# A change to a kernel

A Trainium2 kernel in raw Bass. Each change is traced through the code before it is run; then its result is given, and at the end why.

## The kernel

This version passes the check below. Parts that the changes do not touch are left out, as marked.

~~~python
import math
from contextlib import ExitStack, contextmanager
import concourse.bass as bass
from concourse import mybir
ALU = mybir.AluOpType
ACT = mybir.ActivationFunctionType
F32 = mybir.dt.float32
I32 = mybir.dt.int32
R32 = mybir.dt.float32r
AX_X = mybir.AxisListType.X
P = 128
BATCH = 32
SEQ = 64
DIM = 256
KC = DIM // P
TOKENS = BATCH * SEQ
TILES = TOKENS // P
# ... lines 18 to 32 left out
        def sb(name, shape, dt=F32):
            return ctx.enter_context(nc.sbuf_tensor(unique(name), shape, dt))
        def ps(name, shape, dt=F32):
            return ctx.enter_context(nc.psum_tensor(unique(name), shape, dt))
        def sem(name):
            s = nc.alloc_semaphore(unique(name))
            sems.append(s)
            return s
# ... lines 41 to 47 left out
    def __init__(self, eng, sem, base=0):
        self.eng, self.sem, self.base, self.n = eng, sem, base, 0
# ... lines 50 to 54 left out
    nc.tensor.matmul(dst, lhs[0], rhs[1], start=start, stop=False)
    nc.tensor.matmul(dst, lhs[1], rhs[0], start=False, stop=False)
    return nc.tensor.matmul(dst, lhs[0], rhs[0], start=False, stop=stop)
def keep_busy(nc, dst, operand, n):
    for _ in range(n):
        nc.tensor.matmul(dst, operand, operand, start=True, stop=True)
# ... lines 61 to 70 left out
        def sb(name, shape, dt=F32):
            return ctx.enter_context(nc.sbuf_tensor(unique(name), shape, dt))
        sems = []
        def sem(name):
            s = nc.alloc_semaphore(unique(name))
            sems.append(s)
            return s
# ... lines 78 to 83 left out
        self.s_w, self.s_b = sem("pj_w_loaded"), sem("pj_bias_loaded")
# ... lines 85 to 88 left out
class CrossWeights:
    NCT = 4
    def __init__(self, sb, sem, d, ctxT, wkv=None, bk=None, bv=None, ctx=None, wo=None, bo=None):
# ... lines 92 to 136 left out
    def prepare(self, pool):
        for u in range(2):
            pool.memset(self.V[u][:, :, :, :, :], 0.0).then_inc(self.s_set, 1)
        if self.OWN:
# ... lines 141 to 151 left out
            pool.tensor_copy(self.BVS[:, :, :], self.BV[:, :].unsqueeze(2).broadcast_to([P, KC, P])).then_inc(self.s_const, 1)
# ... lines 153 to 156 left out
class ClippedWeights:
    GB = 4
# ... lines 159 to 191 left out
    def prepare(self, pool):
# ... lines 193 to 218 left out
    def scales(self, dve, g):
# ... lines 220 to 222 left out
        if g >= 2:
            dve.wait_ge(self.s_norm, (g - 1) * self.GB)
# ... lines 225 to 227 left out
    def normalise(self, pool, b):
        g, t = b // self.GB, (b % self.GB) * 2
# ... lines 230 to 254 left out
        sp.dma_start(self.W1[:, :, :], rows_to_sbuf(d["L0_ffn_gW1T"])).then_inc(self.s_w, 16)
        sp.dma_start(self.B1[:, :], d["L0_ffn_gb1_col"]).then_inc(self.s_w, 16)
        sp.dma_start(self.W2S[:, :, :], rows_to_sbuf(d["L0_ffn_gW2T"])).then_inc(self.s_w, 16)
        sp.dma_start(self.B2S[:, :], row(d["L0_ffn_gb2"])).then_inc(self.s_w, 16)
class PositionWeights:
    E, DFF = 8, 1024
    def __init__(self, sb, sem, d):
# ... lines 262 to 270 stand in the diff
                "e p o -> p e o")).then_inc(self.s_w1, 16)
    def load2(self, sp, ob):
        sp.dma_start(self.W2N[:, :, :], self.d["L0_ffn_eW2T"][:, ob * P:(ob + 1) * P, :].rearrange("e p d -> p e d")).then_inc(self.s_w2, 16)
# ... lines 274 to 282 stand in the diff
            last = pool.tensor_copy(self.W1R[:, c, :, :], self.W1N[:, c, :, :].rearrange("p e o -> p o e"))
        last.then_inc(self.s_r1, 1)
    def reorder2(self, pool, ob):
        pool.wait_ge(self.s_w2, 16 * (ob + 1))
        pool.tensor_copy(self.W2R[:, :, :], self.W2N[:, :, :].rearrange("p e d -> p d e")).then_inc(self.s_r2, 1)
    def prepare(self, pool):
        self.reorder1(pool, 0)
# ... lines 290 to 310 left out
class HeadWeights:
# ... lines 312 to 322 left out
    def prepare(self, pool, c):
# ... lines 324 to 338 left out
    E = 8
# ... lines 340 to 357 left out
class QuantisedWeights:
# ... lines 359 to 371 left out
    def prepare(self, pool):
        for n, (src, dst) in enumerate(((self.WI[0], self.W[0]), (self.WI[1], self.W[1]), (self.WDI, self.WD))):
            pool.wait_ge(self.s_w[n], 16)
            pool.tensor_scalar(dst[:, :, :], src[:, :, :], 1.0 / 127.0, None, ALU.mult).then_inc(self.s_f, 1)
class ExpertWeights:
    E, F = 8, 512
    CAP = -(-2 * TOKENS * 5 // (8 * 4))
    def __init__(self, nc, sb, sem, d):
        self.d = d
        E, F, QT = self.E, self.F, self.CAP // P
        self.WG, self.OR, self.BE = sb("rt_w", [P, KC, E]), sb("rt_order", [P, E]), sb("rt_before", [P, P])
        self.BASE, self.SPARE = sb("rt_queue_starts", [P, E]), sb("rt_spare_rows", [P, 2 * TILES])
        self.G = sb("re_gate", [P, 2 * TILES])
# ... lines 385 to 390 left out
        self.xrows = nc.dram_tensor("expert_inputs", (TOKENS, DIM), F32, kind="Internal").ap()
        self.results = nc.dram_tensor("choice_results", (2 * TILES * P + self.E * self.CAP, DIM), F32, kind="Internal").ap()
# ... lines 393 to 408 left out
    def gather(self, pool, e):
        QT = self.CAP // P
# ... lines 411 to 420 left out
class GroupNorm:
# ... lines 422 to 424 left out
    def __init__(self, sb, sem, X, XNT, ident, ST, twice=False, affine=None, residual=False):
        self.X, self.XNT, self.ident, self.ST = X, XNT, ident, ST
# ... lines 427 to 432 left out
        self.shift, self.gain, self.back = sb("gn_shift", [P, TILES]), sb("gn_gain", [P, TILES]), sb("gn_back", [P, TILES])
# ... lines 434 to 437 left out
        self.s_n, self.s_back, self.s_f, self.s_out = sem("rows_normed"), sem("norm_added_back"), sem("norm_flipped"), sem("norm_stored")
# ... lines 439 to 456 left out
    def refine(self, eng, g):
        t = slice(g * self.GROUP, (g + 1) * self.GROUP)
        half, root, step, mean = self.half[:, t, :], self.root[:, t, :], self.step[:, t, :], self.MV[:, t, 0]
        shift, gain, back = self.shift[:, t], self.gain[:, t], self.back[:, t]
# ... lines 461 to 489 left out
        dst = dst.rearrange("p (c k n) -> p c k n", c=KC, k=2)
# ... lines 491 to 506 left out
def layernorm_transposed(nc, X, XNT, ident, ST, twice=False, affine=None, residual=False, rows=None, by_position=False, fresh=False,
                         loads=(), prepare=None, logits=None):
    NU = TILES // 2
    with stage(nc) as (sb, ps, sem):
# ... lines 511 to 524 left out
        with nc.Block() as block:
# ... lines 526 to 591 left out
            def _(act):
# ... lines 593 to 604 left out
                for u in range(NU):
                    act.wait_ge(s_flip, u + 1)
                    cols = slice(2 * u * P, (2 * u + 2) * P)
                    got = flip[u % 4][:, :, :, :]
# ... lines 609 to 618 left out
def project_transposed(nc, XNT, dst, held, chunks, aside=None):
    TC = 512
    NT = TOKENS // TC
    with stage(nc) as (sb, ps, sem):
        W, B, s_w, s_b = held.W, held.B, held.s_w, held.s_b
# ... lines 624 to 629 left out
        jobs = [(t, m) for t in range(NT) for m in range(chunks)]
# ... lines 631 to 705 left out
def cross_attention(nc, X, ST, QT, ident, ones, held, norm, mask=None, loads=(), ahead=None):
    OWN = held.OWN
    NB = BATCH
    WAYS = 4 if OWN else 2
    GR, NR = KC, 4
    FILLS = []
# ... lines 712 to 718 left out
    PLACE = {f: n for n, f in enumerate(FILLS)}
    with stage(nc) as (sb, ps, sem):
# ... lines 721 to 731 left out
        AT = [sb("ca_attendedT", [P, GR, P]) for _ in range(2)]
# ... lines 733 to 761 left out
        s_rb, s_ri, s_rt, s_o, s_at = sem("inv_sums_spread"), sem("inv_sums_ready"), sem("inv_sumsT_ready"), sem("attended"), sem("attendedT_ready")
        NW = 16 * (6 if OWN else 2)
        with nc.Block() as block:
# ... lines 765 to 845 left out
            def _(pe):
                def claim(f):
                    pe.wait_ge(s_empty, PLACE[f])
# ... lines 849 to 1014 left out
            def _(dve):
# ... lines 1016 to 1036 left out
                def attended(b):
                    dve.wait_ge(s_o, b + 1)
                    at = AT[b // 2 % 2][:, :, (b % 2) * SEQ:(b % 2 + 1) * SEQ]
# ... lines 1040 to 1087 left out
def clipped_cross_attention(nc, X, ST, XNT, QT, ident, ones, held, clip):
    NB, M, D = BATCH, 8, 64
    INNER = HEADS * D
    GB = 4
# ... lines 1092 to 1094 left out
    FILLS = [("K", 0, k) for k in range(4)]
# ... lines 1096 to 1099 left out
    PLACE = {f: n for n, f in enumerate(FILLS)}
# ... lines 1101 to 1106 left out
    with stage(nc) as (sb, ps, sem):
# ... lines 1108 to 1133 left out
        s_o, s_rd, s_at = sem("attended"), sem("inv_sums_ready"), sem("attended_scaled")
# ... lines 1135 to 1139 left out
        with nc.Block() as block:
# ... lines 1141 to 1175 left out
            def _(pe):
                def claim(f):
                    if turn(f) > 1:
                        pe.wait_ge(s_empty[bank(f)], turn(f) - 1)
                    return psA[bank(f)]
# ... lines 1181 to 1210 left out
                def scores(b, k):
# ... lines 1212 to 1221 left out
                    for m in range(M):
                        for j in range(2):
                            for h in range(2):
                                half, at = slice(h * D, (h + 1) * D), k * P + j * 64
# ... lines 1226 to 1392 left out
def linear_attention(nc, X, ST, XNT, ident, held, norm):
# ... lines 1394 to 1396 left out
    with stage(nc) as (sb, ps, sem):
# ... lines 1398 to 1406 left out
        A = sb("la_attended", [P, DIM])
        AT = sb("la_attendedT", [P, KC, P])
# ... lines 1409 to 1415 left out
        s_m, s_kv, s_o, s_d, s_a = sem("kv_summed"), sem("kv_ready"), sem("out_ready"), sem("dve_step"), sem("attended_ready")
        s_at, s_atc, s_y, s_x = sem("attended_flipped"), sem("attendedT_ready"), sem("out_projected"), sem("x_updated")
        with nc.Block() as block:
# ... lines 1419 to 1425 left out
            def _(pe):
# ... lines 1427 to 1446 left out
                def attend(i):
# ... lines 1448 to 1453 left out
                    last.then_inc(s_o, 1)
# ... lines 1455 to 1492 left out
            def _(act):
                def take(i):
                    if not is_first(i):
                        act.wait_ge(s_p, i)
                    nc.scalar.copy(XS[:, :, :], XNT[:, :, bass.ds(i * P, P)]).then_inc(s_xs, 1)
# ... lines 1498 to 1500 left out
                def result(i):
                    act.wait_ge(s_at, i + 1)
                    nc.scalar.copy(AT[:, :, :].rearrange("p a b -> p (a b)"), psT[:, 0:DIM]).then_inc(s_atc, 1)
# ... lines 1504 to 1522 left out
            def _(dve):
# ... lines 1524 to 1543 left out
                def divide(i):
                    link = Chain(dve, s_d, i * 2)
                    dve.wait_ge(s_o, i + 1)
# ... lines 1547 to 1549 left out
                    for g in range(2):
                        last = nc.vector.tensor_tensor(A[:, g * P:(g + 1) * P].rearrange("p (h d) -> p h d", h=8),
                                                       O[:, g, 0:P].rearrange("p (h d) -> p h d", h=8),
                                                       rden[:, g, :].unsqueeze(2).broadcast_to([P, 8, 16]), ALU.mult)
                    last.then_inc(s_a, 1)
                def update(i):
                    dve.wait_ge(s_y, i + 1)
                    x = X[:, bass.ds(i, 1), :]
                    nc.vector.tensor_tensor(x, psY[:, 0:DIM].unsqueeze(1), x, ALU.add).then_inc(s_x, 1)
# ... lines 1559 to 1571 left out
                dve.wait_ge(norm.s_back, TILES // 2)
                with dve.Fori(1, LAST) as i:
                    body(i)
                mask_sums(LAST)
                divide(LAST)
                update(LAST - 1)
                update(LAST)
def mixed_experts(nc, X, XNT, ident, ones, held, held_by_position):
    E, DFF, TC = 8, 1024, 512
    NT = TOKENS // TC
    with ExitStack() as outer:
# ... lines 1583 to 1594 stand in the diff
            psH = [ps("mg_psh", [P, 512]) for _ in range(2)]
            psG = ps("mg_psg", [P, 512])
            s_h, s_r, s_p = sem("hidden_projected"), sem("hidden_ready"), sem("batch_sums_ready")
            s_m, s_g, s_o = sem("mean_ready"), sem("gates_projected"), sem("gates_spread")
            jobs = [(m, t) for m in range(KC) for t in range(NT)]
            with nc.Block() as block:
                @block.gpsimd
                def _(pool):
                    held_by_position.prepare(pool)
                @block.tensor
                def _(pe):
                    pe.wait_ge(s_w, 64)
                    for n, (m, t) in enumerate(jobs):
# ... lines 1608 to 1614 left out
                    pe.wait_ge(s_o, 3)
# ... lines 1616 to 1621 left out
                def _(act):
                    act.wait_ge(s_w, 64)
                    for n, (m, t) in enumerate(jobs):
# ... lines 1625 to 1627 left out
                        nc.scalar.activation(hid[n % 2][:, :], psH[n % 2][:, :], ACT.Relu, bias=B1[:, m:m + 1]).then_inc(s_r, 1)
                @block.vector
                def _(dve):
                    SPC = TC // BATCH
                    nc.vector.tensor_reduce(FM[:, :], ident[:, :].rearrange("p (r o e) -> p o r e", r=4, o=4),
                                            mybir.AxisListType.XY, ALU.add).then_inc(s_o, 1)
                    dve.wait_ge(s_w, 64)
                    nc.vector.tensor_copy(W2[:, :, :].rearrange("p c (j e) -> p c j e", e=E),
                                          W2S[:, :, :].unsqueeze(2).broadcast_to([P, KC, P // E, E])).then_inc(s_o, 1)
                    nc.vector.tensor_copy(B2[:, :].rearrange("p (j e) -> p j e", e=E),
                                          B2S[:, :].unsqueeze(1).broadcast_to([1, P // E, E])).then_inc(s_o, 1)
                    for n, (m, t) in enumerate(jobs):
                        dve.wait_ge(s_r, n + 1)
                        nc.vector.tensor_reduce(HM[:, m, t * SPC:(t + 1) * SPC], hid[n % 2][:, :].rearrange("p (s b) -> p s b", b=BATCH),
                                                AX_X, ALU.add).then_inc(s_p, 1)
                    dve.wait_ge(s_p, len(jobs))
                    nc.vector.tensor_scalar(HA[:, :, :], HM[:, :, :], 1.0 / BATCH, None, ALU.mult).then_inc(s_m, 1)
                    dve.wait_ge(s_o, 3)
                    dve.wait_ge(s_g, 1)
                    G = psG[:, 0:SEQ]
# ... lines 1648 to 1655 stand in the diff
    OB = DFF // P
    NU = 4 * OB
# ... lines 1658 to 1679 stand in the diff
    with stage(nc) as (sb, ps, sem):
        EB1, EB2, W1R, W2R = held.EB1, held.EB2, held.W1R, held.W2R
        W1L, W2L = sb("mx_w1", [P, 8, DIM]), sb("mx_w2", [P, 16, P])
        MIXED = [sb("mx_mixed", [P, SEQ * P]) for _ in range(2)]
        HS_ = sb("mx_hidden", [P, 16, P])
        HT = sb("mx_hiddenT", [P, 16, P])
        Y = sb("mx_y", [P, 16, DIM])
        YX = MIXED[0][:, 0:TILES * DIM].rearrange("p (t n) -> p t n", n=DIM)
        PAIR = [ps("mx_mix_ps", [P, 2, 512]) for _ in range(3)]
        SM = [ps("mx_small_ps", [P, 512]) for _ in range(2)]
        s_b, s_r1, s_r2 = held.s_b, held.s_r1, held.s_r2
        s_mix, s_mix_act, s_mix_dve = sem("mixed"), sem("mixed_pair_emptied_by_act"), sem("mixed_pair_emptied_by_dve")
        s_small, s_small_act, s_small_dve = sem("small_job_done"), sem("small_emptied_by_act"), sem("small_emptied_by_dve")
        s_back, s_here, s_x = [sem(f"y_piece{n}_stored") for n in range(3)], [sem(f"y_by_token{h}_loaded") for h in range(2)], sem("x_updated")
        def mixed1(u):
# ... lines 1695 to 1711 stand in the diff
                def store(h, rows, piece):
# ... lines 1713 to 1722 stand in the diff
                    sp.wait_ge(s_r2, ob)
# ... lines 1724 to 1737 stand in the diff
                    ob, half, m = u // 4, u % 2, 4 * u + n
# ... lines 1739 to 1745 stand in the diff
                    for q in range(2):
                        for r in range(4):
                            rows = slice(32 * r, 32 * r + 32)
                            if u % 4 < 2:
                                w = W1L[rows, 4 * half + 2 * (n % 2) + q, (n // 2) * P:(n // 2 + 1) * P]
                            else:
                                w = W2L[rows, 8 * half + 2 * n + q, :]
                            last = nc.tensor.matmul(PAIR[(2 * m + r // 2) % 3][:, r % 2, q * 256:(q + 1) * 256], w,
                                                    GB[rows, :, :, :].rearrange("p k s o -> p (k s o)"), start=True, stop=True)
                    last.then_inc(s_mix, 1)
                def claim(j):
                    e = PLACE[j]
                    if e >= 2:
                        if SMALL[e - 2][0] in BY_ACT:
                            pe.wait_ge(s_small_act, emptied(BY_ACT, e - 2))
# ... lines 1761 to 1786 stand in the diff
                def apply2(u, n):
                    dst = claim(("Y", u, n))
                    if n == 0:
# ... lines 1790 to 1799 stand in the diff
                            last = nc.tensor.matmul(dst[32 * q:32 * q + 32, i * DH:(i + 1) * DH], HT[:, 4 * n + i, 32 * q:32 * q + 32],
                                                    mixed2(u)[:, s, :], start=not first, stop=(i == 3 or not first))
                    last.then_inc(s_small, 1)
                def turn1(ob, n):
                    dst = claim(("T1", ob, n))
                    pe.wait_ge(s_r1, ob + 1)
                    for i in range(4):
                        o = (2 * n + i // KC) * 16
                        last = nc.tensor.transpose(dst[:, i * P:(i + 1) * P], W1R[:, i % KC, o:o + 16, :].rearrange("p o e -> p (o e)"), ident[:, :])
                    last.then_inc(s_small, 1)
                def turn2(ob, n):
                    dst = claim(("T2", ob, n))
                    pe.wait_ge(s_r2, ob + 1)
# ... lines 1813 to 1815 left out
                    last.then_inc(s_small, 1)
                run = {"M": mix, "A": apply1, "F": flip, "Y": apply2, "T1": turn1, "T2": turn2}
                for n in range(NQ):
                    turn1(0, n)
                for n in range(NQ):
                    mix(0, n)
                pe.wait_ge(s_b, 128)
                for u in range(NU):
                    for kind, v, n in order(u):
                        run[kind](v, n)
            def part(u, n, r):
                if u % 4 < 2:
                    c, a = n // 2, n % 2
                    return mixed1(u)[:, c, :, :].rearrange("p s (a q r o) -> p a r q s o", a=2, q=2, r=4)[:, a, r]
                return mixed2(u)[:, :, :].rearrange("p s (n q r o) -> p n r q s o", n=4, q=2, r=4)[:, n, r]
            def bank(u, n, r):
                return PAIR[(2 * (4 * u + n) + r // 2) % 3][:, r % 2, :].rearrange("p (q s o) -> p q s o", q=2, o=4)
            @block.scalar
            def _(act):
                def mixed(u, n):
                    act.wait_ge(s_mix, 4 * u + n + 1)
                    for r in (0, 2):
                        nc.scalar.copy(part(u, n, r), bank(u, n, r)).then_inc(s_mix_act, 1)
# ... lines 1839 to 1846 stand in the diff
                    nc.scalar.copy(HT[:, 4 * n:4 * n + 4, :].rearrange("p a b -> p (a b)"), SM[e % 2][:, :]).then_inc(s_small_act, 1)
                def turned1(ob, n):
# ... lines 1849 to 1855 stand in the diff
                    mixed(0, n)
                for u in range(NU):
# ... lines 1858 to 1863 stand in the diff
                    dve.wait_ge(s_mix, 4 * u + n + 1)
                    for r in (1, 3):
                        nc.vector.tensor_copy(part(u, n, r), bank(u, n, r)).then_inc(s_mix_dve, 1)
                def result(u, n):
                    e = PLACE[("Y", u, n)]
                    dve.wait_ge(s_small, e + 1)
                    y = Y[:, 4 * n:4 * n + 4, u % 2 * DH:(u % 2 + 1) * DH]
                    got = SM[e % 2][:, :].rearrange("p (g n) -> p g n", n=DH)
                    if u // 4 == 0:
# ... lines 1873 to 1883 stand in the diff
                    for kind, v, n in order(u):
                        if kind in run:
                            run[kind](v, n)
                dve.wait_ge(s_here[0], 32)
                nc.vector.tensor_tensor(X[:, :, 0:DH], X[:, :, 0:DH], YX[:, :, 0:DH], ALU.add).then_inc(s_x, 1)
                dve.wait_ge(s_here[1], 64)
                nc.vector.tensor_tensor(X[:, 0:10, DH:DIM], X[:, 0:10, DH:DIM], YX[:, 0:10, DH:DIM], ALU.add).then_inc(s_x, 1)
                dve.wait_ge(s_x, 3)
            @block.gpsimd
            def _(pool):
                for ob in range(1, OB):
                    pool.wait_ge(s_small, PLACE[("T1", ob - 1, 3)] + 1)
                    held.reorder1(pool, ob)
                    pool.wait_ge(s_small, PLACE[("T2", ob - 1, 3)] + 1)
                    held.reorder2(pool, ob)
                pool.wait_ge(s_here[1], 64)
                nc.gpsimd.tensor_tensor(X[:, 10:TILES, DH:DIM], X[:, 10:TILES, DH:DIM], YX[:, 10:TILES, DH:DIM], ALU.add).then_inc(s_x, 1)
def first_maximum(nc, link, onehot, top, scratch, values, order, shape):
    link(nc.vector.tensor_reduce(top, values, AX_X, ALU.max))
    link(nc.vector.tensor_tensor(onehot, values, top.unsqueeze(2).broadcast_to(shape), ALU.is_equal))
    link(nc.vector.tensor_tensor(onehot, onehot, order.unsqueeze(1).broadcast_to(shape), ALU.mult))
    link(nc.vector.tensor_reduce(scratch, onehot, AX_X, ALU.max))
    link(nc.vector.tensor_tensor(onehot, onehot, scratch.unsqueeze(2).broadcast_to(shape), ALU.is_equal))
def route_tokens(nc, XN, ones, held):
    E, CAP = held.E, held.CAP
    CHOICES = 2 * TILES
    QT = CAP // P
    SLOTS = E * QT
    G, SLOT, TOKN, xrows, results = held.G, held.SLOT, held.TOKN, held.xrows, held.results
    WI, WO, WIS, WOS = held.WI, held.WO, held.WIS, held.WOS
    s_ih, s_il, s_oh, s_ol = held.s_ih, held.s_il, held.s_oh, held.s_ol
    with stage(nc) as (sb, ps, sem):
# ... lines 1916 to 1918 left out
        C = [P, CHOICES, E]
        L, PRB, P2 = sb("rt_logits", S), sb("rt_probs", S), sb("rt_probs_left", S)
        OH = sb("rt_onehot", [P, 2, TILES, E])
# ... lines 1922 to 1924 left out
        TOT, PLACE, KM, KB = sb("rt_totals", C), sb("rt_place", C), sb("rt_kept", C), sb("rt_kept_start", C)
# ... lines 1926 to 1931 left out
        A = sb("rt_in_lane", [P, CHOICES, P], R32)
        B = sb("rt_choice_by_slot_tile", [P, CHOICES, 2, SLOTS], R32)
# ... lines 1934 to 1939 left out
        s_eq, s_b, s_a, s_in, s_tok = sem("slot_tiles_matched"), sem("second_values_ready"), sem("lanes_matched"), sem("slots_summed"), sem("slots_ready")
        ZR = 8 * P
        GROUP = 8
        with nc.Block() as block:
# ... lines 1944 to 1963 left out
            def _(pe):
# ... lines 1965 to 1971 left out
                pe.wait_ge(s_b, 2)
# ... lines 1973 to 1978 left out
            def _(act):
                act.wait_ge(s_io, 1)
                nc.scalar.copy(IOTA[:, :], psN[:, 0:P]).then_inc(s_ct, 1)
                act.wait_ge(s_mx, 1)
                nc.scalar.activation(PRB[:, :, :], L[:, :, :], ACT.Exp).then_inc(s_e, 1)
                for c in range(KC):
                    act.wait_ge(held.s_wi, 16)
                    nc.scalar.copy(WIS[0][0][:, c, :], WI[:, c, :]).then_inc(s_ih, 1)
                act.wait_ge(held.s_wo, 16)
                nc.scalar.copy(WOS[0][0][:, :, :], WO[:, :, :]).then_inc(s_oh, 1)
                act.wait_ge(s_eq, 1)
                nc.scalar.activation(B[:, :, 0, :], EQ[:, :, :], ACT.Copy, scale=LANE[:, 0:1]).then_inc(s_b, 1)
            @block.vector
            def _(dve):
# ... lines 1993 to 1996 left out
                nc.vector.tensor_tensor(L[:, :, :], PL, m[:, :].unsqueeze(2).broadcast_to(S), ALU.subtract).then_inc(s_mx, 1)
# ... lines 1998 to 2068 left out
def routed_experts(nc, X, ST, XNT, XN, ident, held):
    E, F, CAP = held.E, held.F, held.CAP
    NF = F // P
    CHOICES = 2 * TILES
    QT = CAP // P
    HALF = CAP // 2
    NU = 2 * NF
    G, SLOT, XR, results = held.G, held.SLOT, held.XR, held.results
    WI, WO, WIS, WOS = held.WI, held.WO, held.WIS, held.WOS
    s_r, s_ih, s_il, s_oh, s_ol = held.s_r, held.s_ih, held.s_il, held.s_oh, held.s_ol
    with stage(nc) as (sb, ps, sem):
# ... lines 2080 to 2111 left out
        with nc.Block() as block:
# ... lines 2113 to 2217 left out
            def _(dve):
# ... lines 2219 to 2230 left out
                def hidden(e):
# ... lines 2232 to 2248 left out
                def result(e, j):
# ... lines 2250 to 2275 left out
def values_by_token(nc, XNT, VA, held):
    with stage(nc) as (sb, ps, sem):
        W, s_w = held.W, held.s_w
        out = [ps("vt_ps", [P, 512]) for _ in range(4)]
        s_mm, s_st, s_zero = sem("multiplied"), sem("stored"), sem("zeros_set")
# ... lines 2281 to 2302 left out
def normed_heads(nc, X, XNT, QKT, VA, ident, held, softmax, norm):
    NX, LAG = 3, 3
    with stage(nc) as (sb, ps, sem):
# ... lines 2306 to 2316 left out
        s_one, s_eps, s_xh, s_xl, s_p, s_b, s_v, s_sq = (sem("zeros_set"), sem("eps_set"), sem("x_high_ready"), sem("x_low_ready"), sem("projected"),
                                                         sem("qk_ready"), sem("values_ready"), sem("squares_ready"))
        s_r, s_rt, s_ri, s_n, s_f, s_out = (sem("squares_summed"), sem("root_taken"), sem("inverse_root_ready"), sem("normed"),
                                            sem("flipped"), sem("stored"))
# ... lines 2321 to 2440 left out
def softmax_attention(nc, X, ST, QKT, VA, ident, held):
    NR = 4
    with stage(nc) as (sb, ps, sem):
# ... lines 2444 to 2453 left out
        AT = [sb("sm_attendedT", [P, KC, P]) for _ in range(2)]
# ... lines 2455 to 2461 left out
        s_t, s_ta, s_td, s_o, s_at, s_y, s_x = (sem("probs_flipped"), sem("first_probsT_ready"), sem("last_probsT_ready"),
                                                sem("attended"), sem("attendedT_ready"), sem("out_projected"), sem("x_updated"))
        with nc.Block() as block:
# ... lines 2465 to 2488 left out
            def _(pe):
                def scores(i):
# ... lines 2491 to 2493 left out
                    for g in range(KC):
                        for b in range(2):
                            at = i * P + b * SEQ
# ... lines 2497 to 2609 left out
def retention_attention(nc, X, ST, QKT, VA, held):
    NR = 4
    with stage(nc) as (sb, ps, sem):
# ... lines 2613 to 2618 left out
        C = [sb("rn_centered", [P, 2, KC, SEQ]) for _ in range(2)]
# ... lines 2620 to 2623 left out
        AT = [sb("rn_attendedT", [P, KC, P]) for _ in range(2)]
# ... lines 2625 to 2629 left out
        s_o, s_rs, s_gm, s_mc, s_c, s_sq, s_ss, s_gv = (sem("attended"), sem("row_sums_ready"), sem("means_spread"), sem("means_ready"),
                                                        sem("centered"), sem("squares_ready"), sem("square_sums_ready"),
                                                        sem("vars_spread"))
        s_va, s_rt, s_rc, s_sc, s_at, s_y, s_x = (sem("vars_ready"), sem("stds_ready"), sem("rstds_ready"), sem("scales_ready"),
                                                  sem("attendedT_ready"), sem("out_projected"), sem("x_updated"))
        with nc.Block() as block:
# ... lines 2636 to 2708 left out
            def _(act):
# ... lines 2710 to 2717 left out
                def result(i):
# ... lines 2719 to 2806 left out
def choose_tiles(nc, X, ident, ones, WHICH, BT, d):
    E = 8
    with stage(nc) as (sb, ps, sem):
        B = sb("ct_b", [E, DIM])
# ... lines 2811 to 2816 left out
        OH = sb("ct_onehot", [P, 1, E])
# ... lines 2818 to 2821 left out
        s_in, s_one, s_w, s_sn, s_sc, s_d, s_oh, s_t, s_oht, s_b = (
# ... lines 2823 to 2868 left out
def tiled_experts(nc, X, XNT, ident, WHICH, BT, held):
    E, GS, RING = 8, 4, 4
    NJ = SEQ // (2 * GS)
    with stage(nc) as (sb, ps, sem):
        W, s_w = held.W, held.s_w
        WS = sb("te_w_picked", [P, RING, GS, KC, DIM])
        Y = [sb("te_y", [P, 2, DIM]) for _ in range(2)]
# ... lines 2876 to 2894 left out
        with nc.Block() as block:
# ... lines 2896 to 2900 left out
            def _(pe):
                keep_busy(nc, psX[1][:, 0, 0:P], ident[:, :], 10)
                def multiply(j):
# ... lines 2904 to 2908 left out
                    for k in range(2):
                        for c in range(KC):
                            for q in range(GS):
                                g = 2 * j + k
                                at = (g * GS + q) * BATCH
# ... lines 2914 to 2973 left out
def gated_recurrence(nc, X, ST, XNT, ident, held, aside, norm):
    TC = 512
    NT = TOKENS // TC
    with stage(nc) as (sb, ps, sem):
# ... lines 2978 to 2986 left out
        s_p, s_z, s_k, s_v, s_zero = (sem("projected"), sem("z_ready"), sem("keep_ready"), sem("input_ready"),
                                           sem("batch_starts_cleared"))
        s_h, s_g, s_ga, s_o, s_t, s_x = (sem("h_ready"), sem("gate_projected"), sem("gate_ready"), sem("out_ready"),
# ... lines 2990 to 3114 left out
def swiglu_quantised(nc, X, XNT, held):
    HID, TC = 768, 512
    NF = HID // P
    NT = TOKENS // TC
    TPC = TC // P
    ORDER = [("up", 0), ("up", 1), ("down", 0), ("up", 2), ("down", 1), ("up", 3), ("down", 2), ("down", 3)]
    with stage(nc) as (sb, ps, sem):
# ... lines 3122 to 3135 left out
        with nc.Block() as block:
# ... lines 3137 to 3171 left out
            def _(act):
                def high_input(t):
                    if t >= 2:
                        act.wait_ge(s_up, (t - 1) * NF)
                    for c in range(KC):
                        nc.scalar.copy(XS[0][:, c, t % 2, :], XNT[:, c, t * TC:(t + 1) * TC]).then_inc(s_xh, 1)
                def high(k):
# ... lines 3179 to 3182 left out
                    nc.scalar.copy(HT[n % 2][0][:, f, :], HF[k % 2][:, :]).then_inc(s_hh, 1)
# ... lines 3184 to 3190 left out
                for f in range(NF):
                    cols = slice(f * P, (f + 1) * P)
                    for u in range(2):
                        nc.scalar.copy(WS[u][0][:, :, cols], W[u][:, :, cols]).then_inc(s_wh, 1)
                for what, n in ORDER:
                    if what == "down":
                        continue
                    for f in range(NF):
# ... lines 3199 to 3202 left out
                        if k == 0:
                            nc.scalar.copy(WDS[0][:, :, :], WD[:, :, :]).then_inc(s_dh, 1)
# ... lines 3205 to 3251 left out
def perceiver(nc, d, out):
    _stages.clear()
    _names.clear()
    _pending.clear()
    kept = []
    with ExitStack() as ctx:
        X = ctx.enter_context(nc.sbuf_tensor("x_resident", [P, TILES, DIM], F32))
        XNT = ctx.enter_context(nc.sbuf_tensor("x_normed_transposed", [P, KC, TOKENS], F32))
        ident = ctx.enter_context(nc.sbuf_tensor("identity", [P, P], F32))
        ones = ctx.enter_context(nc.sbuf_tensor("ones", [P, P], F32))
        ST = ctx.enter_context(nc.sbuf_tensor("x_statistics", [P, TILES, 6], F32))
# ... lines 3263 to 3268 left out
        with held(nc, kept) as (sb, sem):
            a = LinearWeights(sb, sem, d)
            norm = GroupNorm(sb, sem, X, XNT, ident, ST, twice=True, residual=True, affine=(d["L0_attn_gamma_col"], d["L0_attn_beta_col"]))
            with held(nc, kept) as (sb, sem):
                q = ProjectionWeights(sb, sem, d["L0_xattn_Wq"], d["L0_xattn_bq_col"], KC)
                w = CrossWeights(sb, sem, d, ctx4, wkv=d["L0_xattn_Wkv"], bk=d["L0_xattn_bk_col"], bv=d["L0_xattn_bv_col"],
                                 wo=d["L0_xattn_Wo"], bo=d["L0_xattn_bo"])
                layernorm_transposed(nc, X, XNT, ident, ST, fresh=True, loads=(q, w))
                with nc.sbuf_tensor("l0x_qT", [P, KC, TOKENS], F32) as QT:
                    project_transposed(nc, XNT, QT, q, KC, aside=w)
                    cross_attention(nc, X, ST, QT, ident, ones, w, norm, loads=(a,))
            linear_attention(nc, X, ST, XNT, ident, a, norm)
# ... lines 3281 to 3287 stand in the diff
                w = ClippedWeights(sb, sem, d["ctx"], d["L1_xattn_ln_c_w_col"], d["L1_xattn_ln_c_b_col"], d["L1_xattn_Wkv"],
                                   d["L1_xattn_Wo"], d["L1_xattn_bo"])
                with nc.sbuf_tensor("l1x_qT", [P, 8, TOKENS], F32) as QT:
                    with held(nc, kept) as (sb, sem):
                        q = ProjectionWeights(sb, sem, d["L1_xattn_Wq"], None, 8)
                        layernorm_transposed(nc, X, XNT, ident, ST, twice=True, fresh=True,
                                             affine=(d["L1_xattn_ln_l_w_col"], d["L1_xattn_ln_l_b_col"]), loads=(q, w))
                        project_transposed(nc, XNT, QT, q, 8, aside=w)
                    clipped_cross_attention(nc, X, ST, XNT, QT, ident, ones, w, 11.0)
        if "L1a" in STAGES:
            with held(nc, kept) as (sb, sem):
                q, v = ProjectionWeights(sb, sem, d["L1_attn_Wqk"], None, 4), ValueWeights(sb, sem, d["L1_attn_Wv"])
                w = RetentionWeights(sb, sem, d)
                layernorm_transposed(nc, X, XNT, ident, ST, loads=(q, v, w))
# ... lines 3302 to 3306 left out
        if "L1f" in STAGES:
            with nc.sbuf_tensor("x_normed", [P, TILES, DIM], F32) as XN, held(nc, kept) as (sb, sem):
                w = ExpertWeights(nc, sb, sem, d)
                with nc.psum_tensor("rt_psl", [P, 512], F32) as w.psL:
                    layernorm_transposed(nc, X, XNT, ident, ST, rows=XN, loads=(w,), logits=w.logits)
# ... lines 3312 to 3328 left out
        with held(nc, kept) as (sb, sem):
            f = QuantisedWeights(sb, sem, d)
            with held(nc, kept) as (sb, sem):
                a = RecurrenceWeights(sb, sem, d)
                norm = GroupNorm(sb, sem, X, XNT, ident, ST)
                with held(nc, kept) as (sb, sem):
# ... lines 3335 to 3338 left out
                    with nc.sbuf_tensor("l3x_qT", [P, KC, TOKENS], F32) as QT:
# ... lines 3340 to 3425 left out
~~~

## The check

Each version is built for the chip and then run in the instruction-level simulator with its race detector on. The run must end, and the outputs must be finite and agree with the reference within bounds. A version can fail by a data race, a semaphore race, a deadlock, NaN or inf, wrong values, a read of memory that it has not written, or a refusal by the build. The simulator fills memory that was never written with NaN and refuses most reads of bytes that still belong to an earlier tile. The race detector takes semaphore waits and drains, with what follows from them, as order. Queue order serves between TensorE's matmuls and transposes, except in the row-tile case below; on another engine it does not order a compute instruction's write after an earlier compute instruction's read, whatever the distance. It also counts as data races, when nothing orders them, two engines on one PSUM bank and 32-partition quadrant, reads included; two matmuls from different row tiles of one tiling mode into one bank and quadrant; and two Pool instructions in which different Q7 cores both read or both write the same 16 partitions, the cores being counted from each operand's start partition. A wait on an engine's compute instruction covers its earlier compute instructions. Most reads of SBUF or PSUM bytes last written under another tensor's name are refused, padding included.

## Change 1, to the kernel above

~~~diff
--- before.py
+++ after.py
@@ -262,9 +262,9 @@
         self.d = d
         self.W1N, self.W2N = sb("mx_w1_by_input", [P, KC, self.E, P]), sb("mx_w2_by_hidden", [P, self.E, DIM])
         self.W1R, self.W2R = sb("mx_w1_expert_last", [P, KC, P, self.E]), sb("mx_w2_expert_last", [P, DIM, self.E])
-        self.EB1, self.EB2 = sb("mx_b1", [P, self.DFF]), sb("mx_b2", [P, DIM])
+        self.EB1, self.EB2 = sb("mx_b1", [32, 16, 4, 64]), sb("mx_b2", [32, 2, 4, P])
         self.s_w1, self.s_w2, self.s_b = sem("w1_loaded"), sem("w2_loaded"), sem("biases_loaded")
-        self.s_r1, self.s_r2 = sem("w1_reordered"), sem("w2_reordered")
+        self.s_r1, self.s_r2, self.s_zero = sem("w1_reordered"), sem("w2_reordered"), sem("bias_blocks_cleared")
     def load1(self, sp, ob):
         for c in range(KC):
             sp.dma_start(self.W1N[:, c, :, :], self.d["L0_ffn_eW1T"][:, c * P:(c + 1) * P, ob * P:(ob + 1) * P].rearrange(
@@ -274,9 +274,14 @@
     def load(self, sp):
         self.load1(sp, 0)
         self.load2(sp, 0)
-        for r in range(4):
-            sp.dma_start(self.EB1[32 * r:32 * r + self.E, :], self.d["L0_ffn_eb1"]).then_inc(self.s_b, 16)
-            sp.dma_start(self.EB2[32 * r:32 * r + self.E, :], self.d["L0_ffn_eb2"]).then_inc(self.s_b, 16)
+        sp.wait_ge(self.s_zero, 2)
+        for i in range(4):
+            rows = slice(8 * i, 8 * i + 8)
+            sp.dma_start(self.EB1[rows, :, i, :], self.d["L0_ffn_eb1"].rearrange("e (u o) -> e u o", o=64)).then_inc(self.s_b, 16)
+            sp.dma_start(self.EB2[rows, :, i, :], self.d["L0_ffn_eb2"].rearrange("e (u d) -> e u d", d=P)).then_inc(self.s_b, 16)
+    def clear(self, pool):
+        pool.memset(self.EB1[:, :, :, :], 0.0).then_inc(self.s_zero, 1)
+        pool.memset(self.EB2[:, :, :, :], 0.0).then_inc(self.s_zero, 1)
     def reorder1(self, pool, ob):
         pool.wait_ge(self.s_w1, 16 * KC * (ob + 1))
         for c in range(KC):
@@ -1583,12 +1588,13 @@
         def keep(name, shape):
             return outer.enter_context(nc.sbuf_tensor(name, shape, F32))
         GB = keep("me_gate_blocks", [P, 2, SEQ // 2, 4])
-        GR = keep("me_gate_rows", [P, SEQ, BATCH])
+        GR = keep("me_gate_rows", [P, 4, 4, BATCH])
         with stage(nc) as (sb, ps, sem):
             W1, B1, W2S, B2S, s_w = held.W1, held.B1, held.W2S, held.B2S, held.s_w
             W2 = sb("mg_w2_repeated", [P, KC, P])
             B2 = sb("mg_b2_repeated", [1, P])
             FM = sb("mg_four_mask", [P, 4])
+            G4 = sb("mg_group_gates", [P, 4, 4])
             hid = [sb("mg_hidden", [P, TC]) for _ in range(2)]
             HM = sb("mg_hidden_sum", [P, KC, SEQ])
             HA = sb("mg_hidden_mean", [P, KC, SEQ])
@@ -1648,8 +1654,15 @@
                     for o in range(4):
                         nc.vector.tensor_scalar(GB[:, :, :, o], G.rearrange("p (h s) -> p h s", h=2), FM[:, o:o + 1], None,
                                                 ALU.mult).then_inc(s_o, 1)
-                    nc.vector.tensor_copy(GR[:, :, :], G.unsqueeze(2).broadcast_to([P, SEQ, BATCH])).then_inc(s_o, 1)
-                    dve.wait_ge(s_o, 8)
+                    dve.wait_ge(s_o, 7)
+                    own = GB[:, :, :, :].rearrange("p k (m i q) o -> p (k m) i q o", m=2, i=4)
+                    nc.vector.tensor_tensor(G4[:, :, :], own[:, :, 0, :, 0], own[:, :, 1, :, 1], ALU.add).then_inc(s_o, 1)
+                    for o in range(2, 4):
+                        dve.wait_ge(s_o, 6 + o)
+                        nc.vector.tensor_tensor(G4[:, :, :], G4[:, :, :], own[:, :, o, :, o], ALU.add).then_inc(s_o, 1)
+                    dve.wait_ge(s_o, 10)
+                    nc.vector.tensor_copy(GR[:, :, :, :], G4[:, :, :].unsqueeze(3).broadcast_to([P, 4, 4, BATCH])).then_inc(s_o, 1)
+                    dve.wait_ge(s_o, 11)
         position_experts(nc, X, XNT, ident, held_by_position, GB, GR)
 def position_experts(nc, X, XNT, ident, held, GB, GR):
     E, DFF = 8, 1024
@@ -1658,22 +1671,24 @@
     NQ = 4
     GS = 4
     OH, DH = P // 2, DIM // 2
-    def quarters(u):
-        jobs = []
-        if u % 4 == 2:
-            jobs.append(("F", u - 1, 3))
+    def order(u):
+        ob, out = u // 4, []
+        mixes = [("M", u + 1, n) for n in range(NQ)] if u + 1 < NU else []
+        t1 = [("T1", ob + 1, n) for n in range(NQ)] if ob + 1 < OB else []
+        if u % 4 == 0:
+            between = [[("A", u, 0)], [("T2", ob, 0), ("T2", ob, 1)], [("A", u, 1)], [("T2", ob, 2), ("T2", ob, 3)]]
+        elif u % 4 == 1:
+            between = [[("A", u, 0)], [("A", u, 1)], [("F", u, 0), ("F", u, 1)], [("F", u, 2), ("F", u, 3)]]
+        elif u % 4 == 2:
+            between = [[("Y", u, 0), ("Y", u, 1)], t1[0:2], [("Y", u, 2), ("Y", u, 3)], t1[2:4]]
+        else:
+            between = [[("Y", u, n)] for n in range(NQ)]
         for n in range(NQ):
-            jobs.append(("A" if u % 4 < 2 else "Y", u, n))
-            if u % 4 == 0:
-                jobs.append(("T2", u // 4, n))
-            if u % 4 == 1 and n >= 1:
-                jobs.append(("F", u, n - 1))
-            if u % 4 == 2 and u // 4 + 1 < OB:
-                jobs.append(("T1", u // 4 + 1, n))
-        return jobs
-    SMALL = [("T1", 0, n) for n in range(NQ)] + [j for u in range(NU) for j in quarters(u)]
+            out += mixes[n:n + 1] + between[n]
+        return out
+    SMALL = [("T1", 0, n) for n in range(NQ)] + [j for u in range(NU) for j in order(u) if j[0] != "M"]
     PLACE = {j: n for n, j in enumerate(SMALL)}
-    BY_ACT, BY_DVE = ("A", "F", "T1"), ("Y", "T2")
+    BY_ACT, BY_DVE = ("A", "F", "T1", "T2"), ("Y",)
     def emptied(users, n):
         return sum(j[0] in users for j in SMALL[:n + 1])
     back = nc.dram_tensor("me_rows_by_position", (2, SEQ * BATCH, DH), F32, kind="Internal").ap()
@@ -1695,17 +1710,10 @@
             return MIXED[u % 2][:, :].rearrange("p (c s o) -> p c s o", c=KC, s=SEQ)
         def mixed2(u):
             return MIXED[u % 2][:, :].rearrange("p (s d) -> p s d", s=SEQ)
-        def order(u):
-            mixes = [("M", u + 1, n) for n in range(NQ)] if u + 1 < NU else []
-            smalls = quarters(u)
-            out = mixes[0:1]
-            n = 0
-            for j in smalls:
-                if j[0] in ("A", "Y") and n:
-                    out += mixes[n:n + 1]
-                out.append(j)
-                n += j[0] in ("A", "Y")
-            return out
+        def fetch(queue, h, rows):
+            got = back[h].rearrange("(s t b) n -> b s t n", b=2, t=TILES)
+            for b in range(2):
+                queue.dma_start(YX[b * SEQ + rows.start:b * SEQ + rows.stop, :, h * DH:(h + 1) * DH], got[b, rows]).then_inc(s_here[h], 16)
         with nc.Block() as block:
             @block.sync
             def _(sp):
@@ -1713,10 +1721,6 @@
                     to = back[h, rows.start * BATCH:rows.stop * BATCH].rearrange("(g p) n -> p g n", p=P)
                     g = slice(rows.start // GS, rows.stop // GS)
                     sp.dma_start(to, Y[:, g, h * DH:(h + 1) * DH]).then_inc(s_back[piece], 16)
-                def fetch(h, rows):
-                    got = back[h].rearrange("(s t b) n -> b s t n", b=2, t=TILES)
-                    for b in range(2):
-                        sp.dma_start(YX[b * SEQ + rows.start:b * SEQ + rows.stop, :, h * DH:(h + 1) * DH], got[b, rows]).then_inc(s_here[h], 16)
                 for ob in range(1, OB):
                     sp.wait_ge(s_r1, ob)
                     held.load1(sp, ob)
@@ -1724,14 +1728,12 @@
                     held.load2(sp, ob)
                 sp.wait_ge(s_small_dve, emptied(BY_DVE, PLACE[("Y", NU - 2, 3)]))
                 store(0, slice(0, SEQ), 0)
-                sp.wait_ge(s_back[0], 16)
-                fetch(0, slice(0, SEQ))
                 for h in range(2):
                     sp.wait_ge(s_small_dve, emptied(BY_DVE, PLACE[("Y", NU - 1, 2 * h + 1)]))
                     store(1, slice(32 * h, 32 * h + 32), h + 1)
                 for h in range(2):
                     sp.wait_ge(s_back[h + 1], 16)
-                    fetch(1, slice(32 * h, 32 * h + 32))
+                    fetch(sp, 1, slice(32 * h, 32 * h + 32))
             @block.tensor
             def _(pe):
                 def mix(u, n):
@@ -1739,7 +1741,7 @@
                     if n == 0 and u % 4 == 0:
                         pe.wait_ge(s_small_act, emptied(BY_ACT, PLACE[("T1", ob, 3)]))
                     if n == 0 and u % 4 == 2:
-                        pe.wait_ge(s_small_dve, emptied(BY_DVE, PLACE[("T2", ob, 3)]))
+                        pe.wait_ge(s_small_act, emptied(BY_ACT, PLACE[("T2", ob, 3)]))
                     if m >= 1:
                         pe.wait_ge(s_mix_act, 2 * m - 1)
                         pe.wait_ge(s_mix_dve, 2 * m - 1)
@@ -1761,26 +1763,24 @@
                         else:
                             pe.wait_ge(s_small_dve, emptied(BY_DVE, e - 2))
                     return SM[e % 2]
-                def gates(g, r):
-                    return GR[32 * r:32 * r + E, g * GS:(g + 1) * GS, :].rearrange("p s b -> p (s b)")
-                def apply1(u, n):
-                    dst = claim(("A", u, n))
-                    if n == 0:
+                def apply1(u, h):
+                    dst = claim(("A", u, h))
+                    if h == 0:
                         pe.wait_ge(s_mix_act, 2 * (4 * u + 4))
                         pe.wait_ge(s_mix_dve, 2 * (4 * u + 4))
-                    at = u // 4 * P + u % 2 * OH
-                    for i in range(4):
-                        nc.tensor.matmul(dst[:, i * OH:(i + 1) * OH], gates(4 * n + i, n), EB1[32 * n:32 * n + E, at:at + OH], start=(i == 0), stop=False)
-                    for i in range(4):
+                    for n in range(2):
+                        nc.tensor.matmul(dst[:, n * 256:(n + 1) * 256], GR[0:32, 2 * h + n, :, :].rearrange("p q b -> p (q b)"),
+                                         EB1[:, u // 4 * 2 + u % 2, :, :].rearrange("p i o -> p (i o)"), start=(n == 0), stop=False)
+                    for i in range(8):
                         for c in range(KC):
                             for q in range(GS):
-                                s = (4 * n + i) * GS + q
+                                s = (8 * h + i) * GS + q
                                 last = nc.tensor.matmul(dst[32 * q:32 * q + 32, i * OH:(i + 1) * OH], XNT[:, c, s * BATCH:(s + 1) * BATCH],
-                                                        mixed1(u)[:, c, s, :], start=False, stop=(i == 3 and c == KC - 1))
+                                                        mixed1(u)[:, c, s, :], start=False, stop=(i == 7 and c == KC - 1))
                     last.then_inc(s_small, 1)
                 def flip(u, n):
                     dst = claim(("F", u, n))
-                    pe.wait_ge(s_small_act, emptied(BY_ACT, PLACE[("A", u, n)]))
+                    pe.wait_ge(s_small_act, emptied(BY_ACT, PLACE[("A", u, n // 2)]))
                     for i in range(4):
                         last = nc.tensor.transpose(dst[:, i * P:(i + 1) * P], HS_[:, 4 * n + i, :], ident[:, :])
                     last.then_inc(s_small, 1)
@@ -1790,10 +1790,10 @@
                         pe.wait_ge(s_mix_act, 2 * (4 * u + 4))
                         pe.wait_ge(s_mix_dve, 2 * (4 * u + 4))
                     pe.wait_ge(s_small_act, emptied(BY_ACT, PLACE[("F", u // 4 * 4 + 1, n)]))
-                    first, at = u // 4 == 0, u % 2 * DH
+                    first = u // 4 == 0
                     if first:
-                        for i in range(4):
-                            nc.tensor.matmul(dst[:, i * DH:(i + 1) * DH], gates(4 * n + i, n), EB2[32 * n:32 * n + E, at:at + DH], start=(i == 0), stop=False)
+                        nc.tensor.matmul(dst[:, :], GR[0:32, n, :, :].rearrange("p q b -> p (q b)"),
+                                         EB2[:, u % 2, :, :].rearrange("p i d -> p (i d)"), start=True, stop=False)
                     for i in range(4):
                         for q in range(GS):
                             s = (4 * n + i) * GS + q
@@ -1839,8 +1839,8 @@
                 def hidden(u, n):
                     e = PLACE[("A", u, n)]
                     act.wait_ge(s_small, e + 1)
-                    to = HS_[:, 4 * n:4 * n + 4, u % 2 * OH:(u % 2 + 1) * OH]
-                    nc.scalar.activation(to, SM[e % 2][:, 0:4 * OH].rearrange("p (g o) -> p g o", o=OH), ACT.Relu).then_inc(s_small_act, 1)
+                    to = HS_[:, 8 * n:8 * n + 8, u % 2 * OH:(u % 2 + 1) * OH]
+                    nc.scalar.activation(to, SM[e % 2][:, :].rearrange("p (g o) -> p g o", o=OH), ACT.Relu).then_inc(s_small_act, 1)
                 def flipped(u, n):
                     e = PLACE[("F", u, n)]
                     act.wait_ge(s_small, e + 1)
@@ -1849,7 +1849,11 @@
                     e = PLACE[("T1", ob, n)]
                     act.wait_ge(s_small, e + 1)
                     nc.scalar.copy(W1L[:, 2 * n:2 * n + 2, :].rearrange("p a c -> p (a c)"), SM[e % 2][:, :]).then_inc(s_small_act, 1)
-                run = {"M": mixed, "A": hidden, "F": flipped, "T1": turned1}
+                def turned2(ob, n):
+                    e = PLACE[("T2", ob, n)]
+                    act.wait_ge(s_small, e + 1)
+                    nc.scalar.copy(W2L[:, 4 * n:4 * n + 4, :].rearrange("p j f -> p (j f)"), SM[e % 2][:, :]).then_inc(s_small_act, 1)
+                run = {"M": mixed, "A": hidden, "F": flipped, "T1": turned1, "T2": turned2}
                 for n in range(NQ):
                     turned1(0, n)
                 for n in range(NQ):
@@ -1858,6 +1862,8 @@
                     for kind, v, n in order(u):
                         if kind in run:
                             run[kind](v, n)
+                act.wait_ge(s_back[0], 16)
+                fetch(act, 0, slice(0, SEQ))
             @block.vector
             def _(dve):
                 def mixed(u, n):
@@ -1873,11 +1879,7 @@
                         nc.vector.tensor_copy(y, got).then_inc(s_small_dve, 1)
                     else:
                         nc.vector.tensor_tensor(y, got, y, ALU.add).then_inc(s_small_dve, 1)
-                def turned2(ob, n):
-                    e = PLACE[("T2", ob, n)]
-                    dve.wait_ge(s_small, e + 1)
-                    nc.vector.tensor_copy(W2L[:, 4 * n:4 * n + 4, :].rearrange("p j f -> p (j f)"), SM[e % 2][:, :]).then_inc(s_small_dve, 1)
-                run = {"M": mixed, "Y": result, "T2": turned2}
+                run = {"M": mixed, "Y": result}
                 for n in range(NQ):
                     mixed(0, n)
                 for u in range(NU):
@@ -3281,7 +3283,7 @@
         if "L0f" in STAGES:
             with held(nc, kept) as (sb, sem):
                 g, w = GateWeights(sb, sem, d), PositionWeights(sb, sem, d)
-                layernorm_transposed(nc, X, XNT, ident, ST, by_position=True, loads=(g, w))
+                layernorm_transposed(nc, X, XNT, ident, ST, by_position=True, loads=(g, w), prepare=w.clear)
                 mixed_experts(nc, X, XNT, ident, ones, g, w)
         if "L1x" in STAGES:
             with held(nc, kept) as (sb, sem):
~~~

### Trace

1. Hunks in order.
 - PositionWeights: `EB1` becomes [32,16,4,64], `EB2` [32,2,4,128]; new semaphore `s_zero`.
 - `load`: waits `s_zero` 2, then eight DMAs on `s_b`; new `clear` on Pool.
 - mixed_experts: `GR` becomes [P,4,4,BATCH]; new `G4`; more `s_o` steps.
 - position_experts: new `order(u)`; T2 moves from DVE to ACT; `fetch` gets a queue argument.
 - SP: loses the fetch of half 0.
 - PE: `mix` waits on ACT for T2; `apply1` fills a whole SM bank in two jobs per u; bias matmuls read `GR[0:32]`.
 - ACT: `hidden` is wider, `turned2` added, `fetch(act, 0, ...)` at the end.
 - DVE: `turned2` removed. The layernorm call gets `prepare=w.clear`.

2. Bias bytes. `clear` memsets all 32 rows of EB1 and EB2, +1 each. SP waits `s_zero` 2 before DMAs into `EB1[8i:8i+8, :, i, :]`, shape [8,16,64], from eb1 [8,1024] split as 16x64. EB2 takes [8,2,128] from [8,256]. So the memset write precedes the DMA write, and the off-diagonal blocks hold 0. Both memsets start at partition 0, so no two Q7 cores share partitions. Eight DMAs give 8 x 16 = 128, which `pe.wait_ge(s_b, 128)` matches, ahead of the first apply.

3. Could SP hang on `s_zero`? `w.load` comes after `g.load` in `loads=(g, w)`, and the memsets wait on nothing. Where layernorm_transposed calls `prepare`, and with which arguments, is in lines left out. The signature has `prepare=None`; nothing printed makes Pool wait on SP before it. This stays open, but nothing printed supports a hang.

4. Gates. FM[p,o] is 1 where p = 32r + 8o + e. GB[p,k,s,o] = G[p,32k+s] FM[p,o]. `own` splits s into m=2, i=4, q=4. The merge (k m) has strides 128 and 64 with m=2, so it is one dimension of 4. G4 sums own[:, :, o, :, o] for o = 0 to 3; for p in group i only o=i survives, giving G at s = 16n + 4i + q. GR repeats that over 32 batch entries, [P,4,4,32].

5. DVE counts. `s_o` is 3 before GB, 7 after its four writes. Wait 7, the first add makes 8; o=2 waits 8 and makes 9; o=3 waits 9 and makes 10; wait 10, GR makes 11, wait 11. Every read-after-write on DVE is closed by a semaphore, as the Trainium skill's Vector page requires, since it says the pipeline drain alone does not make it safe. The PE wait for 3 is met before the GB steps, which need `s_g`.

6. Bias product. For apply1 with h=1, n=1, i=2: columns start at 256+128 = 384, that is block 6, whose tokens are s = (8+6)*4+q = 56+q. GR index 2h+n = 3 and row group i=2 give s = 48+8+q = 56+q, which agrees. The EB1 index u//4*2 + u%2 times 64 equals the former offset u//4*128 + u%2*64. In apply2 the GR index n and 128-wide blocks i give s = 16n+4i+q, as the product needs.

7. Does `start` wipe anything? By the PSUM page of the Trainium skill, a first matmul clears the bits of the whole bank on the quadrants it writes. The n=0 bias has M=128, so all four quadrants are cleared; the n=1 bias with start=False then finds columns 256 to 511 clear and overwrites. The 32-row column matmuls follow and add onto set bits. In apply2 one start matmul covers 512 columns. 512 fp32 is exactly one bank. Both bias matmuls use row tile 0, so two different row tiles of that mode never meet in the bank.

8. The order, by hand.
 - u=0: M(1,0) A0 M(1,1) T2(0,0) T2(0,1) M(1,2) A1 M(1,3) T2(0,2) T2(0,3).
 - u=1: M(2,0) A0 M A1 M F0 F1 M F2 F3.
 - u=2: M(3,0) Y0 Y1 M T1(1,0..1) M Y2 Y3 M T1(1,2..3).
 - u=3: M and Y alternate.
 - u=31: Y0 to Y3 only, with no mixes; u=30 has no T1.

 `mix(2,0)` waits for T2(0,3), emptied by ACT in u=0. `mix(4,0)`, in u=3, waits for T1(1,3), from u=2. Both are already behind it on the PE and ACT sequences.

9. Can ACT, DVE and PE block each other? ACT and DVE walk the same list, skipping kinds not theirs, so each waits only for PE jobs that PE has reached in that order. PE's claims look at e-2, and `emptied` counts by the new tuples: T2 in BY_ACT, Y alone in BY_DVE; the increments in `turned2` and `result` use `s_small_act` and `s_small_dve` accordingly. F0 in u=1 waits on A(1,0), which ACT does before. No cycle appears.

10. Buffer reuse. W1L: T1(1) is issued in u=2, after M(0) and M(1), its readers. W2L: T2(1) in u=4, after M(2) and M(3), issued in u=1 and u=2. MIXED[(u+1)%2]: M(u+1,0) follows every apply of u-1 on PE, and the copier waits `s_mix`. HS_: A(4) follows F(1,3), and the ACT write waits on PE's later job. Flip n reads groups 4n to 4n+3, inside the eight that A(u, n//2) wrote; `PLACE[("A", u, n // 2)]` closes it. HT: F(5,n) follows Y(3). W1R and W2R: Pool waits for T1(ob-1,3) and T2(ob-1,3), both still in PLACE. PAIR recycling depends only on m, unchanged.

11. The fetch on ACT. YX overlays MIXED[0], last read by Y(30,·). Store 0 is issued after DVE emptied Y(30,3); its completion meets `act.wait_ge(s_back[0], 16)`, so the chain PE, DVE, SP, DMA, ACT orders the overwrite and the DRAM read. Two DMAs bring `s_here[0]` to 32; SP's four bring `s_here[1]` to 64. ACT may issue DMAs. Names used in `fetch` exist before the block.

12. Space, bytes per partition: resident 16384+16384+512+512+384 = 34176. Position weights 4 x 8192 + 16384 + 4096 = 53248. Gate weights about 2176 (their width partly unseen). GB and GR 3072. Stage: 8192+8192+65536+8192+8192+16384 = 114688. The sum is 207360, against about 208 KiB usable. About 5.5 KB remain; residents in lines 3263 to 3268 are not shown, so this is near but fits by what is printed.

13. Forecast: no fault found in values, slots, or waits. The riskiest new access is the overlay write by `fetch(act, 0, ...)`, closed by `act.wait_ge(s_back[0], 16)`. The remaining doubts are the tight SBUF total and the unseen call of `prepare`. A pass is expected.

Verdict before the run: it passes the check (chance of passing: 84 in 100).

### Result

The version passed the check.

## Why change 1 passed

A near version deadlocked:

~~~text
DeadlockException: Deadlock detected!
simulate(): machine quiescent with 29 timeline(s) still parked — deadlock:
  core 0 I-11639: parked on SemWait { wait: SyncWait { sync_type: semaphore, id: 150, ant_name: Some("s8_mixed_1"), wait_mode: sem_ge_imm, wait_value: Some(17), wait_reg: None }, receive_overhead_ns: 8 }
  core 0 I-12254: parked on SemWait { wait: SyncWait { sync_type: semaphore, id: 150, ant_name: Some("s8_mixed_1"), wait_mode: sem_ge_imm, wait_value: Some(17), wait_reg: None }, receive_overhead_ns: 7 }
[cut]
~~~

From that version to this one:

~~~diff
--- before.py
+++ after.py
@@ -1681,7 +1681,7 @@
             between = [[("A", u, 0)], [("A", u, 1)], [("F", u, 0), ("F", u, 1)], [("F", u, 2), ("F", u, 3)]]
         elif u % 4 == 2:
-            between = [[("Y", u, 0), ("Y", u, 1)], t1[0:2], [("Y", u, 2), ("Y", u, 3)], t1[2:3]]
+            between = [[("Y", u, 0), ("Y", u, 1)], t1[0:2], [("Y", u, 2), ("Y", u, 3)], t1[2:4]]
         else:
-            between = [[("Y", u, 0), ("Y", u, 1)], t1[3:4], [("Y", u, 2)], [("Y", u, 3)]]
+            between = [[("Y", u, n)] for n in range(NQ)]
         for n in range(NQ):
             out += mixes[n:n + 1] + between[n]
~~~

The easiest place to break is the position of `("T1", ob + 1, 3)` in `order(u)`. The PE stream runs that list in order, and mixes come one u early. So `order(3)` begins with `("M", 4, 0)`, and `mix` there executes `pe.wait_ge(s_small_act, emptied(BY_ACT, PLACE[("T1", ob, 3)]))` with ob = 1. T1(1,3) must therefore be issued before `order(3)` starts. The line that ensures it is `[("Y", u, 2), ("Y", u, 3)], t1[2:4]]` in the u % 4 == 2 branch: T1(1,2) and T1(1,3) end `order(2)`.

The near version used `t1[2:3]` there and put `t1[3:4]` in the last branch. In `order(3)` the PE would meet M(4,0) first and wait for ACT to empty T1(1,3), a job standing later in the PE's own queue. M(4,0) never issues. ACT and DVE wait in `mixed` for `s_mix` at 4 * 4 + 0 + 1 = 17, the value in the message for `s8_mixed_1`. The two printed waits are likely those of ACT and DVE; the PE's own wait is not printed.

The deciding rule comes from the code: a wait on an in-order queue cannot be met by work that only a later job of that queue starts. The message agrees.

The trace in hindsight. The forecast was right. Step 8 decided it, by listing the orders and noting that `mix(4,0)`, in u=3, waits for T1(1,3), from u=2; step 9 carried that to ACT and DVE. The near version breaks exactly this placement.

Recounted: `s_o` ends at 11, `s_b` reaches 128, `s_here` reaches 32 and 64, and the printed parts with the assumed gate weights sum to 207360 bytes.

Step 3 rested on left-out lines for the call of `prepare`, and step 12 guessed the gate weights at about 2176 bytes. The pass settles that the version builds and that `s_zero` is met in the simulator; a run on a chip is not run.

To carry over. When jobs are moved between rounds of a schedule whose first job is a prefetch for the next round, list each round and check that every job whose result the prefetch waits for stands earlier in the same engine's queue.
